# Gated cross-attention, then top-2 expert-routed self-attention, both with gated residuals

A Trainium2 kernel in raw Bass, and a series of changes to it. Each change is traced through the code, then its result is given.

program runs cross_attention and then expert_attention, each with one instruction queue per engine, and only semaphore counts order the queues against each other. Most products use operands split into a high and a low part and multiplied in the three combinations of PASSES. In expert_attention a batch has 32 score steps; work for the next batch is planned at negative steps, so that a steady loop handles step n of batch b together with step n - STEPS of batch b + 1. Shared products pass through a ring of three banks in ps_r, whose order is ORDER, and a bank is rewritten only after the earlier product in it has been read. In cross_attention the vector engine collects the row statistics of x1 in x1_stats, copies them per batch into all_stats with keep_stats, and turns them into x1_norm at the end.

## The inputs

The reference program's inputs, by name, type and shape:

~~~text
x: float32 [8, 512, 512]
ctx_1024: float32 [8, 512, 512]
g_xattn: float32 [1]
g_ffn: float32 [1]
L0_xattn_w_sim: float32 [1536]
L0_xattn_b_sim: float32 [1]
L0_xattn_W_qv: float32 [2048, 512]
L0_xattn_b_qv: float32 [512]
L0_ffn_Wq: float32 [512, 512]
L0_ffn_Wk: float32 [512, 512]
L0_ffn_Ws: float32 [512, 40]
L0_ffn_Wd: float32 [512, 40]
L0_ffn_Wv: float32 [5, 512, 64]
L0_ffn_Wo: float32 [5, 64, 512]
~~~

## The kernel

This version passes the check below. Parts that the changes do not touch are left out, as marked.

~~~python
from contextlib import ExitStack
import concourse.bass as bass
from concourse import mybir
F32 = mybir.dt.float32
F32R = mybir.dt.float32r
I32 = mybir.dt.int32
BF16 = mybir.dt.bfloat16
ALU = mybir.AluOpType
ACT = mybir.ActivationFunctionType
AX_X = mybir.AxisListType.X
P = 128
EPS = 1e-5
PASSES = ((0, 0), (0, 1), (1, 0))
def mean_rstd(dve, part, stats, size, mean, work, rstd, done, count):
    both, diff, var, guess = work[:, 0:2], work[:, 2], work[:, 3], work[:, 4]
    def written(n):
        dve.wait_ge(done, count + n)
    if part == 0:
        by_kind = stats.rearrange("p t k -> p k t")
        dve.tensor_tensor(both, by_kind[:, 1:3], by_kind[:, 4:6], ALU.add).then_inc(done, 1)
        dve.tensor_tensor(diff, by_kind[:, 1], by_kind[:, 4], ALU.subtract).then_inc(done, 1)
    elif part == 1:
# ... lines 23 to 44 left out
ROOT_PARTS = 14
ROOT_STEPS = 17
def cross_attention(nc, x, ctx, ctx_t, g_xattn, w_sim, w_sim_cols, b_sim, w_qv, b_qv, x1, x1_norm):
    B, T, D = x.shape
    NT, ND = T // P, D // P
    assert NT == ND == 4
    with ExitStack() as mem:
        def sb(name, shape, dt=F32):
            return mem.enter_context(nc.sbuf_tensor(name, shape, dt))
        def sem(name):
            return mem.enter_context(nc.semaphore(name))
# ... lines 56 to 104 left out
        ps_s = mem.enter_context(nc.psum_tensor("ps_s", [P, 2, T], F32))
        ps_h = mem.enter_context(nc.psum_tensor("ps_h", [P, 2, T], F32))
        ps_f = mem.enter_context(nc.psum_tensor("ps_f", [P, 2, D], F32))
        ps_t = mem.enter_context(nc.psum_tensor("ps_t", [P, 4, P], F32))
        ps_b = mem.enter_context(nc.psum_tensor("ps_b", [P, T], F32))
# ... lines 110 to 168 left out
        def of(dram, b):
            return dram[bass.ds(b, 1)].rearrange("o p t d -> (o p) t d")
        def cast_hi(act, pair, k, operand):
            return act.activation(pair[:, 0, k, :], operand[:, k, :], ACT.Copy)
        def take_lo(eng, pair, k, operand):
            return eng.tensor_tensor(pair[:, 1, k, :], operand[:, k, :], pair[:, 0, k, :].bitcast(F32), ALU.subtract)
        def stage_loaded(eng, b, t, use):
            eng.wait_ge(slot_loaded[t], b * (3 * 16) + (use + 1) * 16)
# ... lines 177 to 192 left out
            def load_residual(b):
                sp.dma_start(x_sb[:], of(x_dram, b)).then_inc(res_loaded, 16)
# ... lines 195 to 229 left out
        def _(pool):
            pool.memset(ident[:], 0.0).then_inc(ident_ready, 1)
            pool.memset(ones[:], 1.0).then_inc(ident_ready, 1)
            pool.wait_ge(ident_ready, 2)
            pool.affine_select(out=ident[:], in_=ident[:], compare_op=ALU.not_equal, fill=1.0, base=0,
                               pattern=[[-1, P]], channel_multiplier=1).then_inc(ident_ready, 1)
            def ctx_lo(b):
                for t in range(NT):
                    pool.wait_ge(c_hi, b * NT + t + 1)
                    take_lo(pool, c_2, t, stage).then_inc(c_lo, 1)
            def rest(b):
                for k in range(ND):
                    pool.wait_ge(et_hi, b * ND + k + 1)
                    take_lo(pool, e_t2, k, e_t).then_inc(et_lo, 1)
                for k in range(ND):
                    pool.wait_ge(eh_hi, b * ND + k + 1)
                    take_lo(pool, eh_t2, k, tmp).then_inc(eh_lo, 1)
                pool.wait_ge(res_loaded, b * 16 + 16)
                pool.wait_ge(bias_ready, 1)
                pool.tensor_tensor(x_sb[:], x_sb[:], bias_row[:].unsqueeze(1).broadcast_to([P, NT, D]),
                                   ALU.add).then_inc(xb_ready, 1)
                for k in range(ND):
                    pool.wait_ge(wec_hi, b * ND + k + 1)
                    take_lo(pool, wec, k, tmp).then_inc(wec_lo, 1)
            ctx_lo(0)
            for n in range(2 * ND):
                pool.wait_ge(w_hi, n + 1)
                take_lo(pool, *((wh, n, wh_raw) if n < ND else (weh, n - ND, weh_raw))).then_inc(w_lo, 1)
            with pool.Fori(0, B - 1) as b:
                rest(b)
                ctx_lo(b + 1)
            rest(B - 1)
# ... lines 262 to 332 left out
        def _(dve):
# ... lines 334 to 341 left out
            def normalise_x(b, t):
                if t == 0:
                    dve.wait_ge(newton, b * ROOT_STEPS + ROOT_STEPS)
                if t >= 2:
                    dve.wait_ge(et_ps, b * NT + t - 1)
                    dve.wait_ge(ew1_ready, b * (NT + 1) + t - 1)
                dve.tensor_scalar(e_sb[:, t % 2, :], stage[:, t, :], mean[:, t:t + 1], rstd[:, t:t + 1],
                                  ALU.subtract, ALU.mult).then_inc(e_ready, 1)
                dve.wait_ge(e_ready, b * NT + t + 1)
                dve.tensor_tensor_reduce(out=junk[:, t % 2, :], in0=e_sb[:, t % 2, :], in1=w1_row[:], scale=1.0,
                                         scalar=0.0, op0=ALU.mult, op1=ALU.add,
                                         accum_out=ew1[:, t:t + 1]).then_inc(ew1_ready, 1)
# ... lines 354 to 365 left out
            def front(b, first):
# ... lines 367 to 382 left out
                if not first:
                    x1_row_stats(b - 1, 1)
            def row_max(b, t):
                dve.wait_ge(s_ready, b * NT + t + 1)
                dve.tensor_reduce(nmax[:, t:t + 1], ps_s[:, t % 2, :], AX_X, ALU.max, negate=True).then_inc(
                    nmax_ready, 1)
            def normalise(b, t):
                dve.wait_ge(a_exp, b * NT + t + 1)
                dve.reciprocal(rden[:, t:t + 1], den[:, t:t + 1]).then_inc(rden_ready, 1)
                dve.wait_ge(rden_ready, b * NT + t + 1)
                dve.tensor_scalar(a_sb[:, t % 2, :], a_sb[:, t % 2, :], rden[:, t:t + 1], None,
                                  ALU.mult).then_inc(a_ready, 1)
            def probs_lo(b, t):
                dve.wait_ge(at_hi, b * NT + t + 1)
                dve.tensor_tensor(a_t2[:, 1, :, t * P:(t + 1) * P], ps_t[:],
                                  a_t2[:, 0, :, t * P:(t + 1) * P].bitcast(F32), ALU.subtract).then_inc(at_lo, 1)
# ... lines 399 to 414 left out
            def attended(b, first, more):
# ... lines 416 to 421 left out
                for k in range(ND):
# ... lines 423 to 426 left out
                    if k == 0:
                        dve.wait_ge(b_pe, b * 4 + 1)
                        dve.tensor_reduce(gmax[:], ps_b[0:1, 0:P], AX_X, ALU.max, negate=True).then_inc(b_dve, 1)
                    elif k == 1:
                        dve.wait_ge(b_pe, b * 4 + 2)
# ... lines 432 to 439 left out
                            root(b + 1, part)
                dve.wait_ge(b_pe, b * 4 + 4)
                for k in range(ND):
                    if k >= 2:
                        dve.wait_ge(hc_ready, b * ND + k - 1)
                    dve.tensor_tensor_reduce(out=junk[:, k % 2, :], in0=e_t[:, k, :], in1=ps_b[:], scale=1.0, scalar=0.0,
                                             op0=ALU.mult, op1=ALU.add, accum_out=hc[:, k:k + 1]).then_inc(hc_ready, 1)
                dve.wait_ge(wraw_loaded, 2 * 16)
                for k in range(ND):
                    dve.wait_ge(hc_ready, b * ND + k + 1)
                    dve.wait_ge(eh_lo, b * ND + k + 1)
                    dve.scalar_tensor_tensor(tmp[:, k, :], wc_raw[:, k, :], hc[:, k:k + 1], we_raw[:, k, :],
                                             ALU.mult, ALU.add).then_inc(wec_ready, 1)
                if not first:
                    keep_stats(b - 1)
                if more:
                    normalise_x(b + 1, 0)
                    normalise_x(b + 1, 1)
                if not first:
                    dve.wait_ge(all_stats_done, b)
            def residual(b, t):
                if t == 0:
                    dve.wait_ge(xb_ready, b + 1)
                dve.wait_ge(feat_ps, b * NT + t + 1)
                dve.scalar_tensor_tensor(x_sb[:, t, :], ps_f[:, t % 2, :], gate[:, 0:1], x_sb[:, t, :],
                                         ALU.mult, ALU.add).then_inc(x1_ready, 1)
            def x1_row_stats(b, t):
                dve.wait_ge(x1_ready, b * NT + t + 1)
                dve.bn_stats(x1_stats[:, t, :], x_sb[:, t, :]).then_inc(x1_stats_done, 1)
            def keep_stats(b):
                dve.wait_ge(x1_stats_done, b * NT + NT)
                dve.tensor_scalar(all_stats[:, bass.ds(b * NT, NT), :], x1_stats[:], 1.0, None,
                                  ALU.mult).then_inc(all_stats_done, 1)
            row_stats(0)
            for part in range(ROOT_PARTS):
                root(0, part)
            dve.wait_ge(const_loaded, 5 * 16)
            normalise_x(0, 0)
            normalise_x(0, 1)
            front(0, True)
            dve.wait_ge(gate_ready, 1)
            dve.tensor_scalar(bias_row[:], bias_row[:], gate[:, 0:1], None, ALU.mult).then_inc(bias_ready, 1)
            softmax(0, True)
            attended(0, True, True)
            with dve.Fori(0, B - 2) as b:
                front(b + 1, False)
# ... lines 486 to 494 left out
            keep_stats(B - 1)
            dve.wait_ge(all_stats_done, B)
            all_rstd = x1_norm[:, 0]
            for part in range(ROOT_PARTS):
# ... lines 499 to 504 left out
        def _(pe):
# ... lines 506 to 521 left out
            def scores(b, t):
# ... lines 523 to 527 left out
                product(ps_s[:, t % 2, :], lambda l, k: es_t2[:, l, k, t * P:(t + 1) * P],
                        lambda r, k: c_t2[:, r, k, :], True, True).then_inc(s_ready, 1)
            def turn_a(b, t):
                pe.wait_ge(a_ready, b * NT + t + 1)
# ... lines 532 to 538 left out
            def attend(b, k):
# ... lines 540 to 544 left out
                product(ps_h[:, k % 2, :], lambda l, j: c_2[:, l, j, k * P:(k + 1) * P],
                        lambda r, j: a_t2[:, r, j, :], True, True).then_inc(ht_ps, 1)
            def row_weights(b, step):
                if step == 0:
                    pe.wait_ge(b_dve, b * 6 + 2)
                    pe.transpose(ps_b[0:1, 0:P], pmax[:], ident[:]).then_inc(b_pe, 1)
                elif step == 1:
                    pe.wait_ge(b_dve, b * 6 + 3)
                    pe.matmul(ps_b[:, 0:1], ones[0:1, :], gmax[:], start=True, stop=True).then_inc(b_pe, 1)
                elif step == 2:
                    pe.wait_ge(bexp_ready, b + 1)
                    pe.matmul(ps_b[:, 0:1], ones[:], bsum[:], start=True, stop=True).then_inc(b_pe, 1)
                else:
                    pe.wait_ge(b_dve, b * 6 + 6)
# ... lines 559 to 562 left out
            def feats(b, t, part):
# ... lines 564 to 575 left out
                else:
                    pe.wait_ge(wec_lo, b * ND + ND)
                    pe.wait_ge(et_lo, b * ND + ND)
                    product(out, lambda l, k: e_t2[:, l, k, cols], lambda r, k: wec[:, r, k, :], False,
                            True).then_inc(feat_ps, 1)
            LAST_FEATS = [(2, 2), (3, 0), (3, 1), (3, 2)]
            def first_feats(b, more):
# ... lines 583 to 610 left out
def expert_attention(nc, x1, x1_norm, g_ffn, wq, wk, w_vsd, wo, out):
    B, T, D = x1.shape
    NT, ND = T // P, D // P
    H, DH = 8, 64
    NV = wo.shape[0]
    E = NV // DH
    NL = H * E
    NX = NV + 2 * NL
    PAIRS = H // 2
    KZ = -(-NV // P)
    SCALE = float(DH) ** -0.5
    assert NT == ND == 4 and 2 * DH == P and w_vsd.shape[1] == NX and wq.shape[1] == D and H * DH == D
    SHARED = KZ * P - NV
    def tile_at(k):
        return min(k * P, NV - P)
    STEPS = H * NT
    LAG = 2
    SPLIT_LAG = LAG + 1
    PV_AT = [NT + LAG + 1, NT + LAG + 2, NT + LAG + 3, NT + LAG + 3]
    SUM_AT = PV_AT[-1] + 1
    TURN_O_AT = SUM_AT + NT + 3
    PAIR = 2 * NT
    PARTS = 2
    VALUE_AT = [5, 12, 18, 23]
    TURN_Z_AT = TURN_O_AT + PAIR * (PAIRS - 1) + 4
    PLAN = {-11: [("turn_y", 0, 0), ("turn_y", 1, 0)], -10: [("turn_y", 2, 0), ("turn_y", 3, 0)]}
    Q_AT = [(-6, -6), (2, 2), (6, 7), (18, 18)]
    K_AT = [(-2, -2), (3, 4), (8, 10), (19, 20)]
    EXPERTS_AT = [-9, -8, -5, -4]
    for p in range(PAIRS):
        PLAN.setdefault(TURN_O_AT + PAIR * p, []).append(("turn_o", p, 0))
        for part in range(PARTS):
            PLAN.setdefault(Q_AT[p][part], []).append(("q", p, part))
            PLAN.setdefault(K_AT[p][part], []).append(("k", p, part))
    for t in range(NT):
        PLAN.setdefault(EXPERTS_AT[t], []).append(("experts", t, 0))
        PLAN.setdefault(TURN_Z_AT + 1 + t, []).append(("result", t, 0))
    PLAN[TURN_Z_AT] = [("turn_z", k, 0) for k in range(KZ)]
    NORMALISE_AT = min(PLAN) - 2
    GATES_AT = EXPERTS_AT[-1] + 1
    CUT = 21
    EARLY = CUT - 2
    assert CUT - STEPS <= min(PLAN) and EARLY - STEPS <= NORMALISE_AT
    assert max(PLAN) < CUT + STEPS and max(PLAN) + 1 < EARLY + STEPS
    RING = 3
    ORDER = []
    for n in range(CUT, CUT + STEPS):
        for what in PLAN.get(n, []) + PLAN.get(n - STEPS, []):
            if what[2] == 0:
                ORDER.append(what[:2])
    assert len(ORDER) % RING == 0 and all(n < CUT for what in ORDER[-RING:] for n in PLAN if what + (0,) in PLAN[n])
    def bank_of(what):
        return ORDER.index(what) % RING
    def ended(n):
        return [what[:2] for what in PLAN.get(n, []) if what[0] not in "qk" or what[2] == PARTS - 1]
    with ExitStack() as mem:
        def sb(name, shape, dt=F32):
            return mem.enter_context(nc.sbuf_tensor(name, shape, dt))
        def sem(name):
            return mem.enter_context(nc.semaphore(name + "_2"))
        ident = sb("ident_2", [P, P])
        gate = sb("gate_2", [P, 1])
# ... lines 673 to 705 left out
        ps_s = mem.enter_context(nc.psum_tensor("ps_s_2", [P, 2, T], F32))
        ps_p = mem.enter_context(nc.psum_tensor("ps_p_2", [P, 2, NT, P], F32))
        ps_o = mem.enter_context(nc.psum_tensor("ps_o_2", [P, T], F32))
        ps_r = mem.enter_context(nc.psum_tensor("ps_r_2", [P, RING, D], F32))
# ... lines 710 to 767 left out
        WEIGHT_TILES = [(name, k) for name in ("wq", "wk", "wx", "wo") for k in range(KZ if name == "wo" else ND)]
        def of(dram, b):
            return dram[bass.ds(b, 1)].rearrange("o p t d -> (o p) t d")
        def own_rows(name, k):
            return slice(SHARED if (name, k) == ("wo", KZ - 1) else 0, P)
        def weight_tile(name, half, k):
            return weights[name][own_rows(name, k), half, k, :]
        PASS = ([x_res[:, t, :] for t in range(NT)] + [probs[:, i, :] for i in range(2)] +
                [z_tmp[:].rearrange("p t e k -> p (t e k)")[:, i * D:(i + 1) * D] for i in range(2)])
        def passing(name, k):
            turn = WEIGHT_TILES.index((name, k)) % len(PASS)
            return PASS[turn][own_rows(name, k), 0:weights[name].shape[3]]
        def take_weight_lo(eng, name, k):
            eng.wait_ge(w_hi[name], k + 1)
            eng.tensor_tensor(weight_tile(name, 1, k), passing(name, k), weight_tile(name, 0, k).bitcast(F32),
                              ALU.subtract).then_inc(w_lo[name], 1)
        def head_rows(a):
            return slice(a * DH, a * DH + DH)
        COMPARISONS = 2 * (E - 1)
        V_STEPS = 2 * E - 1
        def pair_values(p, half):
            slot = p % 2 * 2
            return v_st[:, slot:slot + 2, :, half, :].rearrange("p a t k -> p t a k")
        Z_STEPS = 2 * H - 1
        def mix_product(eng, done, tiles, b, h):
            p, a = h // 2, h % 2
            zv = z[:, tiles, :].rearrange("p t (e k) -> p t e k", e=E)
            if a == 0:
                eng.wait_ge(attn_ready, b * PAIRS + p + 1)
            eng.wait_ge(coef_ready, b * PAIRS + p + 1)
            if h:
                eng.wait_ge(done, b * Z_STEPS + 2 * h - 1)
# ... lines 800 to 807 left out
        def vector_tiles(p):
            return 1 if p == 1 else 2
        block = mem.enter_context(nc.Block())
        @block.sync
        def _(sp):
            def load_x1(b):
                sp.dma_start(stage[:], of(x1_dram, b)).then_inc(x1_loaded, 16)
            def load_residual(b):
                sp.dma_start(x_res[:], of(x1_dram, b)).then_inc(xres_loaded, 16)
            def spread_q(b, p):
                sp.wait_ge(q_lo, b * PAIRS + p + 1)
                for a in range(2):
                    for half in range(2):
                        sp.dma_start(q_st[head_rows(half), p % 2, a, :, :].bitcast(F32),
                                     q_nat[head_rows(a), :, :].bitcast(F32)).then_inc(q_spread[p % 2], 16)
            def store(b):
                for t in range(NT):
                    sp.wait_ge(out_ready, b * NT + t + 1)
                    sp.dma_start(of(out_dram, b)[:, t, :], x_res[:, t, :]).then_inc(out_stored, 16)
            def steady(b, more):
                spread_q(b, 3)
                spread_q(b + 1, 0)
                if more:
                    sp.wait_ge(yt_ps, b * NT + 2 * NT)
                    load_x1(b + 2)
                spread_q(b + 1, 1)
                spread_q(b + 1, 2)
                store(b)
                sp.wait_ge(out_stored, (b + 1) * NT * 16)
                load_residual(b + 1)
            load_x1(0)
            sources = {"wq": wq, "wk": wk, "wx": w_vsd, "wo": wo}
            for n, (name, k) in enumerate(WEIGHT_TILES):
                if n >= len(PASS):
                    before, i = WEIGHT_TILES[n - len(PASS)]
                    sp.wait_ge(w_lo[before], i + 1)
                into = passing(name, k)
                sp.dma_start(into, sources[name][k * P:k * P + into.shape[0], :]).then_inc(w_loaded[name][k], 16)
            sp.dma_start(gate_raw[:], g_ffn.partition_broadcast(P)).then_inc(gate_loaded, 16)
            sp.wait_ge(w_lo["wx"], NT)
            load_residual(0)
            spread_q(0, 0)
            sp.wait_ge(yt_ps, NT)
            load_x1(1)
            spread_q(0, 1)
            spread_q(0, 2)
            with sp.Fori(0, B - 2) as b:
                steady(b, True)
            steady(B - 2, False)
            spread_q(B - 1, 3)
            store(B - 1)
            sp.wait_ge(out_stored, B * NT * 16)
        @block.gpsimd
        def _(pool):
            pool.memset(ident[:], 0.0).then_inc(cleared, 1)
            pool.memset(beaten[:], 0.0).then_inc(cleared, 1)
            pool.memset(wo2[0:SHARED, :, KZ - 1, :].bitcast(F32), 0.0).then_inc(cleared, 1)
            pool.wait_ge(cleared, 3)
            pool.affine_select(out=ident[:], in_=ident[:], compare_op=ALU.not_equal, fill=1.0, base=0,
                               pattern=[[-1, P]], channel_multiplier=1).then_inc(ident_ready, 1)
            for name, k in WEIGHT_TILES:
                if name in ("wq", "wk"):
                    take_weight_lo(pool, name, k)
            def mix_values(b, p, first=False):
                count = (b * PAIRS + p) * V_STEPS
                if p == 0:
                    pool.wait_ge(pick_ready, b + 1)
                    pool.wait_ge(xv_ready, b * NT + NT)
                if p >= 2 or not first:
                    pool.wait_ge(v_lo, b * PAIRS + p - 1)
                acc = v_acc[:, p % 2]
                shape = [P, NT, 2, DH]
                for e in range(E):
                    pool.tensor_tensor(v_tmp[:] if e else acc, xv[:, :, e, :].unsqueeze(2).broadcast_to(shape),
                                       pick[:, 0, :, 2 * p:2 * p + 2, e].unsqueeze(3).broadcast_to(shape),
                                       ALU.mult).then_inc(v_steps, 1)
                    pool.wait_ge(v_steps, count + 2 * e + (0 if e else 1))
                    if e:
                        pool.tensor_tensor(acc, acc, v_tmp[:], ALU.add).then_inc(v_steps, 1)
                        pool.wait_ge(v_steps, count + 2 * e + 1)
            def mix_pair(b, p):
                for h in (2 * p, 2 * p + 1):
                    mix_product(pool, z_pool, slice(vector_tiles(p), NT), b, h)
                    mix_sum(pool, z_pool, slice(vector_tiles(p), NT), b, h)
            for p in range(3):
                mix_values(0, p, True)
            with pool.Fori(0, B - 1) as b:
                mix_values(b, 3)
                mix_pair(b, 0)
                mix_pair(b, 1)
                mix_values(b + 1, 0)
                mix_pair(b, 2)
                mix_values(b + 1, 1)
                mix_pair(b, 3)
                mix_values(b + 1, 2)
            mix_values(B - 1, 3)
            for p in range(PAIRS):
                mix_pair(B - 1, p)
        @block.scalar
        def _(act):
# ... lines 908 to 911 left out
            act.activation(gate[:], gate_raw[:], ACT.Tanh).then_inc(gate_ready, 1)
            def normalise(b):
                act.wait_ge(norm_ready, b + 1)
                act.wait_ge(x1_loaded, b * 16 + 16)
                for t in (2, 3):
                    act.activation(stage[:, t, :], stage[:, t, :], ACT.Identity, bias=norm[:, 1, t:t + 1],
                                   scale=norm[:, 0, t:t + 1]).then_inc(y_act, 1)
# ... lines 919 to 930 left out
            def value_hi(b, p, first):
                act.wait_ge(v_steps, (b * PAIRS + p + 1) * V_STEPS)
                if p >= 2 or not first:
                    act.wait_ge(o_ps, b * H + 2 * p - 2)
                act.activation(pair_values(p, 0), v_acc[:, p % 2], ACT.Copy).then_inc(v_hi, 1)
# ... lines 936 to 940 left out
            def part_hi(b, name, n, first):
                ps = ps_r[:, bank_of((name, n)), :]
                if name == "turn_y":
                    act.wait_ge(yt_ps, b * NT + n + 1)
                    if n == 0 and not first:
                        act.wait_ge(k_ps, b * PAIRS)
                    act.activation(y_t2[:, 0, :, n * P:(n + 1) * P], ps.rearrange("p (k t) -> p k t", k=ND),
                                   ACT.Copy).then_inc(yt_hi, 1)
                elif name == "experts":
                    act.wait_ge(ex_ps, b * NT + n + 1)
                    if n == 0 and not first:
                        act.wait_ge(v_steps, b * PAIRS * V_STEPS)
                        act.wait_ge(mask_ready, b)
                    act.activation(logits[:, :, n * H:(n + 1) * H, :],
# ... lines 955 to 958 left out
                elif name == "q":
                    act.wait_ge(q_ps, b * PAIRS + n + 1)
                    if n:
                        act.wait_ge(q_spread[(n - 1) % 2], b * (PAIRS * 32) + ((n - 1) // 2 + 1) * 64)
                    elif not first:
                        act.wait_ge(q_spread[1], b * (PAIRS * 32))
                    act.activation(q_nat[:, 0, :], ps, ACT.Copy, scale=SCALE).then_inc(q_hi, 1)
                elif name == "k":
                    act.wait_ge(k_ps, b * PAIRS + n + 1)
                    for a in range(2):
                        own = head_rows(a)
                        act.activation(k_st[own, n % 2, a, :], ps[own, :], ACT.Copy).then_inc(k_hi, 1)
                elif name == "turn_o":
                    act.wait_ge(to_ps, b * PAIRS + n + 1)
                    if n:
                        act.wait_ge(z_dve, b * Z_STEPS + 4 * n - 1)
# ... lines 975 to 977 left out
                elif name == "turn_z":
                    act.wait_ge(zt_ps, b * KZ + n + 1)
                    act.activation(z_t2[:, 0, n, :], ps, ACT.Copy).then_inc(zt_hi, 1)
            def step(b, n, first=False):
                for h in range(H):
                    if n == NT * h + SUM_AT:
                        out_half(b, h, first)
                if 0 <= n - SPLIT_LAG < STEPS:
                    probs_hi(b, n - SPLIT_LAG, first)
                if 0 <= n < STEPS:
                    scores_exp(b, n, first)
                for name, i in ended(n - 1):
                    if name != "turn_z":
                        part_hi(b, name, i, first)
                if n == TURN_Z_AT:
                    for k in range(KZ):
                        part_hi(b, "turn_z", k, first)
                if n in VALUE_AT:
                    value_hi(b, VALUE_AT.index(n), first)
                if n == NORMALISE_AT:
                    normalise(b)
                if n == GATES_AT:
                    act.wait_ge(logits_ready, b * NT + NT)
                    act.activation(sig[:], logits[:, 0], ACT.Exp, scale=-1.0).then_inc(sig_exp, 1)
            for n in range(EARLY - STEPS, EARLY):
                step(0, n, True)
            with act.Fori(0, B - 1) as b:
                for n in range(EARLY, EARLY + STEPS):
                    step(b, n)
                    step(b + 1, n - STEPS)
            for n in range(EARLY, EARLY + STEPS):
                step(B - 1, n)
        @block.vector
        def _(dve):
            def take_norm(b):
                if not (isinstance(b, int) and b == 0):
                    dve.wait_ge(y_act, b * 2)
                dve.tensor_scalar(norm[:], x1_norm[:, :, bass.ds(b * NT, NT)], 1.0, None, ALU.mult).then_inc(norm_ready, 1)
            def normalise(b):
                dve.wait_ge(norm_ready, b + 1)
                dve.wait_ge(x1_loaded, b * 16 + 16)
                for t in (0, 1):
                    dve.tensor_scalar(stage[:, t, :], stage[:, t, :], norm[:, 0, t:t + 1], norm[:, 1, t:t + 1], ALU.mult,
                                      ALU.add).then_inc(y_dve, 1)
            def row_max(b, n):
                dve.wait_ge(s_ready, b * STEPS + n + 1)
                dve.tensor_reduce(nmax[:, n:n + 1], ps_s[:, n % 2, :], AX_X, ALU.max, negate=True).then_inc(nmax_ready, 1)
            def probs_lo(b, n):
                h, t = n // NT, n % NT
                dve.wait_ge(pt_hi, b * STEPS + n + 1)
                dve.tensor_tensor(pt2[:, h % 2, 1, :, t * P:(t + 1) * P], ps_p[:, n % 2],
                                  pt2[:, h % 2, 0, :, t * P:(t + 1) * P].bitcast(F32), ALU.subtract).then_inc(pt_lo, 1)
            def value_lo(b, p):
                dve.wait_ge(v_hi, b * PAIRS + p + 1)
                dve.tensor_tensor(pair_values(p, 1), v_acc[:, p % 2], pair_values(p, 0).bitcast(F32),
                                  ALU.subtract).then_inc(v_lo, 1)
            def out_sum(b, h, first):
                p, a = h // 2, h % 2
                dve.wait_ge(o_half, b * H + h + 1)
                if a == 0 and (p or not first):
                    dve.wait_ge(to_ps, b * PAIRS + p)
                dve.tensor_tensor(o_t[head_rows(a), :], ps_o[DH:P, :], o_tmp[DH:P, :], ALU.add).then_inc(o_ready, 1)
            def row_sums(b, p):
                dve.wait_ge(p_exp, b * STEPS + PAIR * p + PAIR)
                heads = slice(2 * p, 2 * p + 2)
                dve.reciprocal(rden[:, heads, :], den[:, heads, :]).then_inc(rden_ready, 1)
            def coefficients(b, p):
                heads = slice(2 * p, 2 * p + 2)
                dve.wait_ge(rden_ready, b * PAIRS + p + 1)
                if p == 0:
                    dve.wait_ge(mask_ready, b + 1)
                dve.tensor_tensor(coef[:, heads], pick[:, 1, :, heads, :].rearrange("p t h e -> p h t e"),
                                  rden[:, heads, :].unsqueeze(3).broadcast_to([P, 2, NT, E]),
                                  ALU.mult).then_inc(coef_ready, 1)
            def part_lo(b, name, n):
                ps = ps_r[:, bank_of((name, n)), :]
                if name == "turn_y":
                    cols = slice(n * P, (n + 1) * P)
                    dve.wait_ge(yt_hi, b * NT + n + 1)
                    dve.tensor_tensor(y_t2[:, 1, :, cols], ps.rearrange("p (k t) -> p k t", k=ND),
                                      y_t2[:, 0, :, cols].bitcast(F32), ALU.subtract).then_inc(yt_lo, 1)
                elif name == "q":
                    dve.wait_ge(q_hi, b * PAIRS + n + 1)
                    dve.scalar_tensor_tensor(q_nat[:, 1, :], ps, SCALE, q_nat[:, 0, :].bitcast(F32), ALU.mult,
                                             ALU.subtract).then_inc(q_lo, 1)
                elif name == "k":
                    for a in range(2):
                        own, other = head_rows(a), head_rows(1 - a)
                        dve.wait_ge(k_hi, b * H + 2 * n + a + 1)
                        dve.tensor_tensor(k_st[other, n % 2, a, :], ps[own, :], k_st[own, n % 2, a, :].bitcast(F32),
                                          ALU.subtract).then_inc(k_lo, 1)
                elif name == "turn_z":
                    dve.wait_ge(zt_hi, b * KZ + n + 1)
                    dve.tensor_tensor(z_t2[:, 1, n, :], ps, z_t2[:, 0, n, :].bitcast(F32),
                                      ALU.subtract).then_inc(zt_lo, 1)
                elif name == "result":
                    if n == 0:
                        dve.wait_ge(xres_loaded, b * 16 + 16)
                        dve.wait_ge(gate_ready, 1)
                    dve.wait_ge(res_ps, b * NT + n + 1)
                    dve.scalar_tensor_tensor(x_res[:, n, :], ps, gate[:, 0:1], x_res[:, n, :],
                                             ALU.mult, ALU.add).then_inc(out_ready, 1)
            def compare(b, experts):
                dve.wait_ge(logits_ready, b * NT + NT)
                flat = logits[:].rearrange("p s g e -> p (s g) e")
                groups = 2 * NT * H
                for k in experts:
                    for others, before in ((slice(k + 1, E), ALU.is_gt), (slice(0, k), ALU.is_ge)):
                        if others.stop > others.start:
                            dve.tensor_tensor(beaten[:, :, k, others], flat[:, :, others],
                                              flat[:, :, k:k + 1].broadcast_to([P, groups, others.stop - others.start]),
                                              before).then_inc(compared, 1)
            def count_better(b):
                dve.wait_ge(sig_exp, b + 1)
                dve.tensor_scalar(sig[:], sig[:], 1.0, None, ALU.add).then_inc(gates, 1)
                dve.wait_ge(compared, (b + 1) * COMPARISONS)
                dve.tensor_reduce(rank, beaten[:], AX_X, ALU.add).then_inc(gates, 1)
            def route_values(b, first):
                dve.wait_ge(gates, b * 3 + 1)
                dve.reciprocal(sig[:], sig[:]).then_inc(gates, 1)
                if not first:
                    dve.wait_ge(v_steps, b * PAIRS * V_STEPS)
                dve.wait_ge(gates, b * 3 + 3)
                dve.scalar_tensor_tensor(pick[:, 0].rearrange("p t h e -> p (t h) e"), rank[:, 0:NT * H], 1.5, sig[:],
                                         ALU.is_lt, ALU.mult).then_inc(pick_ready, 1)
            def route_out(b, first):
                if not first:
                    dve.wait_ge(coef_ready, b * PAIRS)
                dve.tensor_scalar(pick[:, 1].rearrange("p t h e -> p (t h) e"), rank[:, NT * H:], 1.5, None,
                                  ALU.is_lt).then_inc(mask_ready, 1)
            def step(b, n, part, first=False):
                spread(b, n, part)
                if part == 0:
                    if n == NORMALISE_AT:
                        take_norm(b)
                    if 0 <= n - SPLIT_LAG < STEPS:
                        probs_lo(b, n - SPLIT_LAG)
                    for h in range(H):
                        if n == NT * h + SUM_AT:
                            out_sum(b, h, first)
                elif part == 1:
                    for p in range(PAIRS):
                        for what in "qk":
                            if (what, p) in ended(n - 1 if p == 0 else n - 2):
                                part_lo(b, what, p)
                    if n == TURN_Z_AT:
                        for k in range(KZ):
                            part_lo(b, "turn_z", k)
                    if n - 1 in VALUE_AT:
                        value_lo(b, VALUE_AT.index(n - 1))
                    for name, i in ended(n - 1):
                        if name in ("turn_y", "result"):
                            part_lo(b, name, i)
                    if n == GATES_AT:
                        compare(b, range(0, E // 2))
                    if n == GATES_AT + 1:
                        compare(b, range(E // 2, E))
                    if n == -1:
                        count_better(b)
                    if n == 0:
                        route_values(b, first)
                    if n == 1:
                        route_out(b, first)
                    if n == NORMALISE_AT:
                        normalise(b)
            def spread(b, n, place):
                for p in range(PAIRS):
                    at = PAIR * p + TURN_O_AT
                    if (n, place) == (PAIR * p + PAIR, 0):
                        row_sums(b, p)
                    if (n, place) == (PAIR * p + PAIR, 2):
                        coefficients(b, p)
                    for (step_at, place_at), mix, h in zip(MIX_LAST if p == PAIRS - 1 else MIX_PLACES,
                                                           (mix_product, mix_sum) * 2, (0, 0, 1, 1)):
                        if (n, place) == (at + step_at, place_at):
                            mix(dve, z_dve, slice(0, vector_tiles(p)), b, 2 * p + h)
            MIX_PLACES = [(2, 0), (2, 2), (3, 1), (4, 0)]
            MIX_LAST = [(1, 2), (2, 0), (2, 2), (3, 0)]
            dve.wait_ge(cleared, 3)
            for n in range(EARLY - STEPS, EARLY):
                if n >= 0:
                    row_max(0, n)
                for part in range(3):
                    step(0, n, part, True)
                if n == NORMALISE_AT:
                    for name, k in WEIGHT_TILES:
                        if name in ("wx", "wo"):
                            take_weight_lo(dve, name, k)
            with dve.Fori(0, B - 1) as b:
                for n in range(EARLY, EARLY + STEPS):
                    row_max(*((b, n) if n < STEPS else (b + 1, n - STEPS)))
                    for part in range(3):
                        step(b, n, part)
                        step(b + 1, n - STEPS, part)
            for n in range(EARLY, EARLY + STEPS):
                if n < STEPS:
                    row_max(B - 1, n)
                for part in range(3):
                    step(B - 1, n, part)
        @block.tensor
        def _(pe):
            pe.wait_ge(ident_ready, 1)
            def wait_read(b, what):
                name, n = what
                if name == "turn_y":
                    pe.wait_ge(yt_lo, b * NT + n + 1)
                elif name == "experts":
                    pe.wait_ge(logits_ready, b * NT + n + 1)
                    pe.wait_ge(xv_ready, b * NT + n + 1)
                elif name == "q":
                    pe.wait_ge(q_lo, b * PAIRS + n + 1)
                elif name == "k":
                    pe.wait_ge(k_lo, b * H + 2 * n + 2)
                elif name == "turn_o":
                    pe.wait_ge(attn_ready, b * PAIRS + n + 1)
                elif name == "turn_z":
                    pe.wait_ge(zt_lo, b * KZ + n + 1)
                else:
                    pe.wait_ge(out_ready, b * NT + n + 1)
            AHEAD = {what[:2] for n in PLAN if n < CUT for what in PLAN[n]}
            def wait_bank(b, what, first, last):
                place = ORDER.index(what) - RING
                while True:
# ... lines 1201 to 1208 left out
            def shared_part(b, name, n, part, first, last):
# ... lines 1210 to 1212 left out
                if name == "turn_y":
                    pe.wait_ge(*((y_dve, b * 2 + n + 1) if n < 2 else (y_act, b * 2 + n - 1)))
                    for k in range(ND):
                        end = pe.transpose(ps[:, k * P:(k + 1) * P], stage[:, n, k * P:(k + 1) * P], ident[:])
                    end.then_inc(yt_ps, 1)
                elif name in "qk":
# ... lines 1219 to 1229 left out
                    if part == PARTS - 1:
                        end.then_inc(q_ps if name == "q" else k_ps, 1)
                elif name == "experts":
                    pe.wait_ge(yt_lo, b * NT + n + 1)
# ... lines 1234 to 1252 left out
                else:
                    if n == 0:
                        pe.wait_ge(zt_lo, b * KZ + KZ)
                        pe.wait_ge(w_lo["wo"], KZ)
                    every = [(k, l, r) for k in range(KZ) for l, r in PASSES]
                    for m, (k, l, r) in enumerate(every):
# ... lines 1259 to 1261 left out
            def scores(b, n, first):
                h, t = n // NT, n % NT
                slot, a = h // 2 % 2, h % 2
                if n % PAIR == 0:
                    pe.wait_ge(q_spread[slot], b * (PAIRS * 32) + (h // 4 + 1) * 64)
                    pe.wait_ge(k_lo, b * H + h + 2)
                if n >= 2 or not first:
# ... lines 1269 to 1280 left out
            def values(b, h, k, first):
                if k == 0:
                    pe.wait_ge(pt_lo, b * STEPS + NT * h + NT)
                    pe.wait_ge(v_lo, b * PAIRS + h // 2 + 1)
                    if h or not first:
                        pe.wait_ge(o_ready, b * H + h)
# ... lines 1287 to 1289 left out
                if k == NT - 1:
                    end.then_inc(o_ps, 1)
            def step(b, n, first=False, last=False):
                if 0 <= n < STEPS:
                    scores(b, n, first)
                if 0 <= n - LAG < STEPS:
                    turn_probs(b, n - LAG, first)
                for h in range(H):
                    for k in range(NT):
                        if n == NT * h + PV_AT[k]:
                            values(b, h, k, first)
                for name, i, part in PLAN.get(n, []):
                    shared_part(b, name, i, part, first, last)
# ... lines 1303 to 1310 left out
def program(nc, x, ctx, ctx_t, g_xattn, g_ffn, w_sim, w_sim_cols, b_sim, w_qv, b_qv, wq, wk, w_vsd, wo, x1, out):
    B, T, _ = x.shape
    with nc.sbuf_tensor("x1_norm", [P, 2, B * T // P], F32) as x1_norm:
        cross_attention(nc, x, ctx, ctx_t, g_xattn, w_sim, w_sim_cols, b_sim, w_qv, b_qv, x1, x1_norm)
        expert_attention(nc, x1, x1_norm, g_ffn, wq, wk, w_vsd, wo, out)
def kernel(x, ctx_1024, g_xattn, g_ffn, L0_xattn_w_sim, L0_xattn_b_sim, L0_xattn_W_qv, L0_xattn_b_qv,
# ... lines 1317 to 1322 left out
    D = x.shape[2]
# ... lines 1324 to 1342 left out
    for name, a in arrays.items():
        a = np.ascontiguousarray(a)
        feed[f"in_{name}"] = a
        args[name] = nc.dram_tensor(f"in_{name}", a.shape, mybir.dt.from_np(a.dtype), kind="ExternalInput").ap()
    out = nc.dram_tensor("out_dram", x.shape, F32, kind="ExternalOutput").ap()
    x1 = nc.dram_tensor("x1_dram", x.shape, F32, kind="Internal").ap()
# ... lines 1349 to 1352 left out
~~~

## The check

Each version is built for the chip and then run in the instruction-level simulator with its race detector on. The run must end, and the outputs must be finite and agree with the reference within bounds. A version can fail by a data race (a PSUM bank conflict among them), a semaphore race, a deadlock, NaN or inf, wrong values, a read of memory that it has not written, or a refusal by the build. The simulator fills memory that was never written with NaN and refuses most reads of bytes that still belong to an earlier tile.

## Change 1, to the kernel above

~~~diff
--- before.py
+++ after.py
@@ -455,15 +455,15 @@
                 if more:
                     normalise_x(b + 1, 0)
                     normalise_x(b + 1, 1)
-                if not first:
-                    dve.wait_ge(all_stats_done, b)
             def residual(b, t):
                 if t == 0:
                     dve.wait_ge(xb_ready, b + 1)
                 dve.wait_ge(feat_ps, b * NT + t + 1)
                 dve.scalar_tensor_tensor(x_sb[:, t, :], ps_f[:, t % 2, :], gate[:, 0:1], x_sb[:, t, :],
                                          ALU.mult, ALU.add).then_inc(x1_ready, 1)
-            def x1_row_stats(b, t):
+            def x1_row_stats(b, t, first=False):
+                if t == 0 and not first:
+                    dve.wait_ge(all_stats_done, b)
                 dve.wait_ge(x1_ready, b * NT + t + 1)
                 dve.bn_stats(x1_stats[:, t, :], x_sb[:, t, :]).then_inc(x1_stats_done, 1)
             def keep_stats(b):
@@ -1136,7 +1136,6 @@
                         count_better(b)
                     if n == 0:
                         route_values(b, first)
-                    if n == 1:
                         route_out(b, first)
                     if n == NORMALISE_AT:
                         normalise(b)
~~~

The change moves the wait on all_stats_done from the end of attended to the t == 0 call of x1_row_stats, and issues route_out at n == 0, directly after route_values, instead of at n == 1. Two things are to be checked: whether keep_stats has read x1_stats before bn_stats rewrites it, and whether every coef_ready increment that route_out awaits comes from coefficients calls issued before it.

keep_stats(b - 1) stands in attended(b) and adds 1 to all_stats_done, so batches 0 to b - 1 add b. x1_row_stats(b, 0) now executes `dve.wait_ge(all_stats_done, b)` ahead of its bn_stats, so the copy has read x1_stats before row 0 is rewritten. This place holds.

coefficients(b, p) is issued where `(n, place) == (PAIR * p + PAIR, 2)`: steps 8, 16, 24 and 32, always in part 2. In the steady loop at n = 32, part 1 calls step(b, 32, 1) and then step(b + 1, 0, 1). That second call now runs route_out(b + 1), which waits for coef_ready >= (b + 1) * 4.

Take b = 0. Steps 8 and 16 ran in the opening loop and step 24 in the steady loop, so coef_ready is 3 and the wait asks for 4. The fourth increment belongs to coefficients(0, 3) in part 2 of the same n, behind the wait on the same in-order queue. The vector engine waits for itself. SP then stops in spread_q(1, 1), whose q_lo comes from a later vector step. The kernel deadlocks.

Verdict: it deadlocks.

Result: the version deadlocked.

~~~text
DeadlockException: Deadlock detected!
simulate(): machine quiescent with 15 timeline(s) still parked — deadlock:
  Core 0: DVE waits for an instruction of its own.
  The program has branches, so an instruction said to be still to come may never run.
  Core 0: DVE is stuck at I-3719 (TensorScalarPtr, kernel.py:1106): coef_ready_2 (Sem224) is 3 and must be >= 4. DVE I-3594 (TensorTensor, kernel.py:1049) adds 1 on each pass of its loop, and DVE is stuck in that loop at I-3719; 5 more instructions would add to it.
  Core 0: PE is stuck at I-4900 (Matmult, kernel.py:1278): pt_lo_2 (Sem217) is 30 and must be >= 31. DVE I-3483 (TensorTensor, kernel.py:1028) adds 1 on each pass of its loop, and DVE is stuck in that loop at I-3719; 47 more instructions would add to it.
  Core 0: SP is stuck at I-2062 (DMACopy, kernel.py:82
~~~

## Change 2, to the kernel above

~~~diff
--- before.py
+++ after.py
@@ -455,8 +455,6 @@
                 if more:
                     normalise_x(b + 1, 0)
                     normalise_x(b + 1, 1)
-                if not first:
-                    dve.wait_ge(all_stats_done, b)
             def residual(b, t):
                 if t == 0:
                     dve.wait_ge(xb_ready, b + 1)
~~~

The change removes the wait on all_stats_done that closes attended for every batch after the first, and leaves the other waits as they were. Two things are to be checked: whether keep_stats's read of x1_stats stays ordered before the next batch's bn_stats writes it, and whether all writes to all_stats are complete before the closing root parts read it.

keep_stats(b - 1) stands near the end of attended(b), behind the four instructions that fill tmp and raise wec_ready. residual(b, t) waits `dve.wait_ge(feat_ps, b * NT + t + 1)`; PE raises feat_ps after `pe.wait_ge(wec_lo, b * ND + ND)`, and Pool forms wec_lo from that tmp. Behind the tmp instructions attended(b) issues only keep_stats and normalise_x, so a residual(b, t) that can be released stands behind keep_stats(b - 1). x1_row_stats(b, t) waits for x1_ready from residual(b, t) before bn_stats. The Trainium skill's PSUM page calls the VectorE queue strict FIFO, so that increment comes after keep_stats has read x1_stats.

keep_stats writes `all_stats[:, bass.ds(b * NT, NT), :]`, four rows that belong to one batch, and adds 1 to all_stats_done. attended covers batches 0 to B - 2 and the closing `keep_stats(B - 1)` makes B. `dve.wait_ge(all_stats_done, B)` stands ahead of the closing root parts and asks for all B, so every slice is written before it is read.

Verdict: it passes the check.

Result: the version passed the check.

## Change 3, to the kernel above

~~~diff
--- before.py
+++ after.py
@@ -464,6 +464,8 @@
                 dve.scalar_tensor_tensor(x_sb[:, t, :], ps_f[:, t % 2, :], gate[:, 0:1], x_sb[:, t, :],
                                          ALU.mult, ALU.add).then_inc(x1_ready, 1)
             def x1_row_stats(b, t):
+                if t == 0 and not (isinstance(b, int) and b == 0):
+                    dve.wait_ge(all_stats_done, b)
                 dve.wait_ge(x1_ready, b * NT + t + 1)
                 dve.bn_stats(x1_stats[:, t, :], x_sb[:, t, :]).then_inc(x1_stats_done, 1)
             def keep_stats(b):
@@ -1105,41 +1107,41 @@
                     dve.wait_ge(coef_ready, b * PAIRS)
                 dve.tensor_scalar(pick[:, 1].rearrange("p t h e -> p (t h) e"), rank[:, NT * H:], 1.5, None,
                                   ALU.is_lt).then_inc(mask_ready, 1)
-            def step(b, n, part, first=False):
-                spread(b, n, part)
-                if part == 0:
-                    if n == NORMALISE_AT:
-                        take_norm(b)
-                    if 0 <= n - SPLIT_LAG < STEPS:
-                        probs_lo(b, n - SPLIT_LAG)
-                    for h in range(H):
-                        if n == NT * h + SUM_AT:
-                            out_sum(b, h, first)
-                elif part == 1:
-                    for p in range(PAIRS):
-                        for what in "qk":
-                            if (what, p) in ended(n - 1 if p == 0 else n - 2):
-                                part_lo(b, what, p)
-                    if n == TURN_Z_AT:
-                        for k in range(KZ):
-                            part_lo(b, "turn_z", k)
-                    if n - 1 in VALUE_AT:
-                        value_lo(b, VALUE_AT.index(n - 1))
-                    for name, i in ended(n - 1):
-                        if name in ("turn_y", "result"):
-                            part_lo(b, name, i)
-                    if n == GATES_AT:
-                        compare(b, range(0, E // 2))
-                    if n == GATES_AT + 1:
-                        compare(b, range(E // 2, E))
-                    if n == -1:
-                        count_better(b)
-                    if n == 0:
-                        route_values(b, first)
-                    if n == 1:
-                        route_out(b, first)
-                    if n == NORMALISE_AT:
-                        normalise(b)
+            def step(b, n, first=False):
+                if 0 <= n < STEPS:
+                    row_max(b, n)
+                spread(b, n, 0)
+                if n == NORMALISE_AT:
+                    take_norm(b)
+                if 0 <= n - SPLIT_LAG < STEPS:
+                    probs_lo(b, n - SPLIT_LAG)
+                for h in range(H):
+                    if n == NT * h + SUM_AT:
+                        out_sum(b, h, first)
+                spread(b, n, 1)
+                for p in range(PAIRS):
+                    if ("q", p) in ended(n - 1 if p == 0 else n - 2):
+                        part_lo(b, "q", p)
+                if n == TURN_Z_AT:
+                    for k in range(KZ):
+                        part_lo(b, "turn_z", k)
+                if n - 1 in VALUE_AT:
+                    value_lo(b, VALUE_AT.index(n - 1))
+                for name, i in ended(n - 1):
+                    if name in ("turn_y", "k", "result"):
+                        part_lo(b, name, i)
+                if n == GATES_AT:
+                    compare(b, range(0, E // 2))
+                if n == GATES_AT + 1:
+                    compare(b, range(E // 2, E))
+                if n == -1:
+                    count_better(b)
+                if n == 0:
+                    route_values(b, first)
+                    route_out(b, first)
+                if n == NORMALISE_AT:
+                    normalise(b)
+                spread(b, n, 2)
             def spread(b, n, place):
                 for p in range(PAIRS):
                     at = PAIR * p + TURN_O_AT
@@ -1155,25 +1157,17 @@
             MIX_LAST = [(1, 2), (2, 0), (2, 2), (3, 0)]
             dve.wait_ge(cleared, 3)
             for n in range(EARLY - STEPS, EARLY):
-                if n >= 0:
-                    row_max(0, n)
-                for part in range(3):
-                    step(0, n, part, True)
+                step(0, n, True)
                 if n == NORMALISE_AT:
                     for name, k in WEIGHT_TILES:
                         if name in ("wx", "wo"):
                             take_weight_lo(dve, name, k)
             with dve.Fori(0, B - 1) as b:
                 for n in range(EARLY, EARLY + STEPS):
-                    row_max(*((b, n) if n < STEPS else (b + 1, n - STEPS)))
-                    for part in range(3):
-                        step(b, n, part)
-                        step(b + 1, n - STEPS, part)
+                    step(b, n)
+                    step(b + 1, n - STEPS)
             for n in range(EARLY, EARLY + STEPS):
-                if n < STEPS:
-                    row_max(B - 1, n)
-                for part in range(3):
-                    step(B - 1, n, part)
+                step(B - 1, n)
         @block.tensor
         def _(pe):
             pe.wait_ge(ident_ready, 1)
~~~

The change adds an all_stats_done wait to x1_row_stats, merges the vector engine's three-part step into one call that includes row_max, and issues route_out at n == 0. Two things are to be checked: whether row_max runs once per score step, in an order that the other engines' waits allow, and whether coefficients for the previous batch is issued before route_out waits on coef_ready.

row_max now opens step for 0 <= n < STEPS. The opening loop covers n = -13 to 18 and issues 19 of them; a steady trip issues steps 19 to 31 of b and 0 to 18 of b + 1, which is 32; the closing loop issues 13. That makes 32 per batch. From n = 32 on, row_max(b + 1, n - 32) follows all of step(b, n). ACT keeps the same order: probs_hi, out_half and part_hi of step(b, n) stand ahead of scores_exp(b + 1, n - 32), so what they raise, pt_hi, o_half and zt_hi among it, needs no later row_max. Within one batch, k_hi follows scores_exp(b, n), and row_max(b, n) precedes the part_lo that awaits it.

coefficients(b, 3) is issued by spread(b, 32, 2), the last line of step(b, 32). step(b + 1, 0) with route_out(b + 1) comes after it, so all (b + 1) * 4 increments of coef_ready are ahead of the wait.

The added all_stats_done wait asks for b, the same count that attended(b) has already awaited.

Verdict: it passes the check.

Result: the version passed the check.

## Change 4, to the kernel above

~~~diff
--- before.py
+++ after.py
@@ -1155,10 +1155,7 @@
             MIX_LAST = [(1, 2), (2, 0), (2, 2), (3, 0)]
             dve.wait_ge(cleared, 3)
             for n in range(EARLY - STEPS, EARLY):
-                if n >= 0:
-                    row_max(0, n)
-                for part in range(3):
-                    step(0, n, part, True)
+                step(0, n, True)
                 if n == NORMALISE_AT:
                     for name, k in WEIGHT_TILES:
                         if name in ("wx", "wo"):
~~~

The change replaces the row_max call and the three step calls per n in the vector engine's opening loop with the single call step(0, n, True), and leaves the definition of step as it was. Two things are to be checked: whether that call issues the work of all three parts with first set, and whether nmax_ready is incremented for each of the first batch's opening score steps.

The definition is still `def step(b, n, part, first=False)`, so True lands in part and first stays False. `if part == 0` fails, `elif part == 1` holds because True equals 1, and spread(b, n, True) matches only place 1. Parts 0 and 2 are not issued.

The loop begins at EARLY - STEPS = -13, which is NORMALISE_AT. Part 1 there calls normalise(0), whose first line `dve.wait_ge(norm_ready, b + 1)` asks for 1. norm_ready is raised by take_norm, which step calls only under `part == 0`; the count is 0, and the later calls of take_norm stand behind this wait. ACT's normalise(0) waits for the same count, and PE's first turn_y waits for y_dve >= 1. The take_weight_lo loop after the call is never reached, so SP cannot pass `sp.wait_ge(w_lo["wx"], NT)`. Everything is parked.

nmax_ready is raised only in row_max, and the opening loop has lost its 19 calls for n = 0 to 18. That second fault lies behind the stop at n = -13. The kernel deadlocks.

Verdict: it deadlocks.

Result: the version deadlocked.

~~~text
DeadlockException: Deadlock detected!
simulate(): machine quiescent with 29 timeline(s) still parked — deadlock:
  core 0 I-2005: parked on SemWait { wait: SyncWait { sync_type: semaphore, id: 185, ant_name: Some("wx_lo_2"), wait_mode: sem_ge_imm, wait_value: Some(4), wait_reg: None }, receive_overhead_ns: 0 }
  core 0 I-2182: parked on SemWait { wait: SyncWait { sync_type: semaphore, id: 199, ant_name: Some("pick_ready_2"), wait_mode: sem_ge_imm, wait_value: Some(1), wait_reg: None }, receive_overhead_ns: 8 }
  core 0 I-2593: parked on SemWait { wait: SyncWait { sync_type: semaphore, id: 187, ant_name: Some("norm_ready_2"), wait_mode: sem_ge_imm, wait_value: Some(1), wait_reg: None }, receive_overhead_ns: 4 }
[cut]
~~~

## Change 5, on top of change 3

~~~diff
--- before.py
+++ after.py
@@ -455,8 +455,6 @@
                 if more:
                     normalise_x(b + 1, 0)
                     normalise_x(b + 1, 1)
-                if not first:
-                    dve.wait_ge(all_stats_done, b)
             def residual(b, t):
                 if t == 0:
                     dve.wait_ge(xb_ready, b + 1)
@@ -464,8 +462,6 @@
                 dve.scalar_tensor_tensor(x_sb[:, t, :], ps_f[:, t % 2, :], gate[:, 0:1], x_sb[:, t, :],
                                          ALU.mult, ALU.add).then_inc(x1_ready, 1)
             def x1_row_stats(b, t):
-                if t == 0 and not (isinstance(b, int) and b == 0):
-                    dve.wait_ge(all_stats_done, b)
                 dve.wait_ge(x1_ready, b * NT + t + 1)
                 dve.bn_stats(x1_stats[:, t, :], x_sb[:, t, :]).then_inc(x1_stats_done, 1)
             def keep_stats(b):
@@ -634,26 +630,22 @@
     PAIR = 2 * NT
     PARTS = 2
     VALUE_AT = [5, 12, 18, 23]
+    GATES_AT = -5
     TURN_Z_AT = TURN_O_AT + PAIR * (PAIRS - 1) + 4
     PLAN = {-11: [("turn_y", 0, 0), ("turn_y", 1, 0)], -10: [("turn_y", 2, 0), ("turn_y", 3, 0)]}
-    Q_AT = [(-6, -6), (2, 2), (6, 7), (18, 18)]
-    K_AT = [(-2, -2), (3, 4), (8, 10), (19, 20)]
-    EXPERTS_AT = [-9, -8, -5, -4]
-    for p in range(PAIRS):
-        PLAN.setdefault(TURN_O_AT + PAIR * p, []).append(("turn_o", p, 0))
+    for p, (q_at, k_at) in enumerate([(-5, -3), (2, 4), (7, 9), (17, 19)]):
         for part in range(PARTS):
-            PLAN.setdefault(Q_AT[p][part], []).append(("q", p, part))
-            PLAN.setdefault(K_AT[p][part], []).append(("k", p, part))
+            PLAN.setdefault(q_at + part, []).append(("q", p, part))
+            PLAN.setdefault(k_at + part, []).append(("k", p, part))
+        PLAN.setdefault(TURN_O_AT + PAIR * p, []).insert(0, ("turn_o", p, 0))
     for t in range(NT):
-        PLAN.setdefault(EXPERTS_AT[t], []).append(("experts", t, 0))
-        PLAN.setdefault(TURN_Z_AT + 1 + t, []).append(("result", t, 0))
+        PLAN.setdefault(-9 + t, []).append(("experts", t, 0))
+    for t, n in enumerate([1, 2, 2, 3]):
+        PLAN.setdefault(TURN_Z_AT + n, []).append(("result", t, 0))
     PLAN[TURN_Z_AT] = [("turn_z", k, 0) for k in range(KZ)]
-    NORMALISE_AT = min(PLAN) - 2
-    GATES_AT = EXPERTS_AT[-1] + 1
+    NORMALISE_AT = min(PLAN)
     CUT = 21
-    EARLY = CUT - 2
-    assert CUT - STEPS <= min(PLAN) and EARLY - STEPS <= NORMALISE_AT
-    assert max(PLAN) < CUT + STEPS and max(PLAN) + 1 < EARLY + STEPS
+    assert min(PLAN) >= CUT - STEPS and max(PLAN) < CUT + STEPS
     RING = 3
     ORDER = []
     for n in range(CUT, CUT + STEPS):
@@ -1001,13 +993,13 @@
                 if n == GATES_AT:
                     act.wait_ge(logits_ready, b * NT + NT)
                     act.activation(sig[:], logits[:, 0], ACT.Exp, scale=-1.0).then_inc(sig_exp, 1)
-            for n in range(EARLY - STEPS, EARLY):
+            for n in range(CUT - STEPS, CUT):
                 step(0, n, True)
             with act.Fori(0, B - 1) as b:
-                for n in range(EARLY, EARLY + STEPS):
+                for n in range(CUT, CUT + STEPS):
                     step(b, n)
                     step(b + 1, n - STEPS)
-            for n in range(EARLY, EARLY + STEPS):
+            for n in range(CUT, CUT + STEPS):
                 step(B - 1, n)
         @block.vector
         def _(dve):
@@ -1119,9 +1111,9 @@
                     if n == NT * h + SUM_AT:
                         out_sum(b, h, first)
                 spread(b, n, 1)
-                for p in range(PAIRS):
-                    if ("q", p) in ended(n - 1 if p == 0 else n - 2):
-                        part_lo(b, "q", p)
+                for name, i in ended(n - 2):
+                    if name == "q":
+                        part_lo(b, name, i)
                 if n == TURN_Z_AT:
                     for k in range(KZ):
                         part_lo(b, "turn_z", k)
@@ -1130,9 +1122,9 @@
                 for name, i in ended(n - 1):
                     if name in ("turn_y", "k", "result"):
                         part_lo(b, name, i)
-                if n == GATES_AT:
+                if n == GATES_AT + 1:
                     compare(b, range(0, E // 2))
-                if n == GATES_AT + 1:
+                if n == GATES_AT + 2:
                     compare(b, range(E // 2, E))
                 if n == -1:
                     count_better(b)
@@ -1156,17 +1148,17 @@
             MIX_PLACES = [(2, 0), (2, 2), (3, 1), (4, 0)]
             MIX_LAST = [(1, 2), (2, 0), (2, 2), (3, 0)]
             dve.wait_ge(cleared, 3)
-            for n in range(EARLY - STEPS, EARLY):
+            for n in range(CUT - STEPS, CUT):
                 step(0, n, True)
                 if n == NORMALISE_AT:
                     for name, k in WEIGHT_TILES:
                         if name in ("wx", "wo"):
                             take_weight_lo(dve, name, k)
             with dve.Fori(0, B - 1) as b:
-                for n in range(EARLY, EARLY + STEPS):
+                for n in range(CUT, CUT + STEPS):
                     step(b, n)
                     step(b + 1, n - STEPS)
-            for n in range(EARLY, EARLY + STEPS):
+            for n in range(CUT, CUT + STEPS):
                 step(B - 1, n)
         @block.tensor
         def _(pe):
~~~

The change removes both all_stats_done waits that guard x1_stats, respaces the entries of PLAN, sets NORMALISE_AT to min(PLAN), and cuts the scalar and vector loops at CUT. Two things are to be checked: whether keep_stats's read of x1_stats stays ordered before the next bn_stats write, and whether under the new PLAN every wait for a ps_r bank or for y_dve can be met.

bn_stats for batch b waits for x1_ready from residual(b, t). residual awaits feat_ps, which PE raises after wec_lo, made from the tmp tiles that attended(b) writes just ahead of keep_stats(b - 1). So residual(b, t) is queued behind keep_stats(b - 1), and on VectorE's strict FIFO, as the Trainium skill's TensorE page describes it, x1_ready comes after that read of x1_stats.

min(PLAN) is -11, equal to CUT - STEPS, so the first loop step runs take_norm and normalise. In steady state the vector engine's step(b, 21) needs PE's scores(b, 21), issued before turn_y of step -11, so y_dve is raised without a circle.

Entry i of ORDER reuses the bank of entry i - 3. turn_y 1 and 2 at n = 21 and 22 follow q 3 and k 3, read at 20 and 21. turn_y 3 follows turn_y 0, read at -10 from data of step -11. turn_z at 45 follows reads at 42 and 43; result 3 at 48 follows a read at 47; k 3 at 51 follows one at 49. Remaining entries have reads at earlier steps.

Verdict: it passes the check.

Result: the version passed the check.

## Change 6, on top of change 3

~~~diff
--- before.py
+++ after.py
@@ -455,8 +455,6 @@
                 if more:
                     normalise_x(b + 1, 0)
                     normalise_x(b + 1, 1)
-                if not first:
-                    dve.wait_ge(all_stats_done, b)
             def residual(b, t):
                 if t == 0:
                     dve.wait_ge(xb_ready, b + 1)
@@ -1164,10 +1162,15 @@
                             take_weight_lo(dve, name, k)
             with dve.Fori(0, B - 1) as b:
                 for n in range(EARLY, EARLY + STEPS):
-                    step(b, n)
-                    step(b + 1, n - STEPS)
+                    row_max(*((b, n) if n < STEPS else (b + 1, n - STEPS)))
+                    for part in range(3):
+                        step(b, n, part)
+                        step(b + 1, n - STEPS, part)
             for n in range(EARLY, EARLY + STEPS):
-                step(B - 1, n)
+                if n < STEPS:
+                    row_max(B - 1, n)
+                for part in range(3):
+                    step(B - 1, n, part)
         @block.tensor
         def _(pe):
             pe.wait_ge(ident_ready, 1)
~~~

The change removes the all_stats_done wait at the end of attended, and has the vector engine's steady and closing loops call row_max and then step with part as third argument. Two things are to be checked: whether the wait in x1_row_stats orders keep_stats's read of x1_stats before bn_stats, and whether those loops issue each row_max and each piece of step once per n.

x1_row_stats(b, 0) waits for all_stats_done >= b, and keep_stats adds 1 per batch, so batches 0 to b - 1 have been copied before bn_stats rewrites row 0. Batch 0 has no earlier copy. This place holds without the wait in attended.

In the version it starts from, `def step(b, n, first=False)` runs a whole step and opens with `row_max(b, n)`. The third argument is first, so each of the three calls repeats the step. On the first steady trip, b = 0 and n = 19, the loop issues row_max(0, 19) and step(0, 19, 0) issues it again. Both write nmax[:, 19:20] from ps_s[:, 1]. The wait between them, s_ready >= 20, concerns PE and is already met; the second reduce awaits nothing from the first. The race detector rejects the second write.

Both calls apply the same reduce to the same slot, so this overlap is the smaller fault. The second is larger: nmax_ready gains 4 per score step and all other pieces run three times. It begins with this same repeated instruction, where the race is met first.

Verdict: it fails with a data race.

Result: the version failed with a data race.

~~~text
RaceCondition: Single-core race (core 0)
WRITE(nmax_2) without proper synchronization with prior op WRITE(nmax_2) which is DVE instruction #876, but this WRITE is only synchronized with DVE instructions through #872.
Prior Instruction I-3472 : DVE TensorReduce wait:S[s_ready_2]>=R[DVE_tmp_3469] out=[dt.float32@nmax_2_set+19:[[32, 128], [1, 1]]] in=[dt.float32@ps_s_2_set+512:[[1024, 128], [1, 512]]] op=AluOpType.max axis=AxisListType.X negate=True  update:S[nmax_ready_2]++1
Current Instruction I-3474 : DVE TensorReduce wait:S[s_ready_2]>=R[DVE_tmp_3469] out=[dt.float32@nmax_2_set+19:[[32, 128], [1, 1]]] in=[dt.float32@ps_s_2_set+512:[[1024, 128], [1, 512]]] op=AluOpType.max axis=AxisListType.X negate=True  update:S[nmax_ready_2]++1
~~~
